# A change to a kernel

A Trainium2 kernel in Tile for eight cores. Each change is traced through the code before it is run; then its result is given, and at the end why.

## The inputs

From the reference program:

~~~python
kernel_name = 'mk_xattn_ffn_d1_seqx_r4_b990bf'
~~~

The reference program's inputs, by name, type and shape, before any split over the cores:

~~~text
x: bfloat16 [4, 512, 512]
ctx_2048: bfloat16 [4, 1024, 512]
L0_xattn_Wq: bfloat16 [512, 512]
L0_xattn_Wg: bfloat16 [512, 512]
L0_xattn_bg: bfloat16 [512]
L0_xattn_Wkv: bfloat16 [1024, 512]
L0_xattn_Wo: bfloat16 [512, 512]
L0_ffn_Wr: bfloat16 [512, 8]
L0_ffn_We: bfloat16 [8, 512, 512]
L0_ffn_be: bfloat16 [8, 512]
~~~

## The kernel

This version passes the check below.

~~~python
import contextlib
from concourse import bass, mybir
from concourse.libnrt import (
    PhysicalAddress,
    get_dma_mask_from_physical,
    logical_to_physical_core_id,
)
BF = mybir.dt.bfloat16
F32 = mybir.dt.float32
AF = mybir.ActivationFunctionType
ALU = mybir.AluOpType
WARM = 24
WARM2 = 6
EPS2_HI = 134.0 * 2.0**-26
def input_shard_spec():
    return {
        "x": (("core_a", "core_b"), "hbm", None),
        "ctx_2048": (("core_a", "core_b"), "hbm", None),
    }
def kernel(tc, ins, outs):
    ET = mybir.EngineType
    with tc.manual_schedule(engines={ET.PE, ET.Activation, ET.DVE, ET.SP, ET.Pool}):
        _body(tc, ins, outs)
def _body(tc, ins, outs):
    nc = tc.nc
    out = outs[0]
    x, ctx = ins["x"], ins["ctx_2048"]
    Wq, Wg, bg = ins["L0_xattn_Wq"], ins["L0_xattn_Wg"], ins["L0_xattn_bg"]
    Wkv, Wo = ins["L0_xattn_Wkv"], ins["L0_xattn_Wo"]
    Wr, We, be = ins["L0_ffn_Wr"], ins["L0_ffn_We"], ins["L0_ffn_be"]
    groups = [list(range(8))]
    with (
        tc.sbuf_pool(name="const", bufs=1) as cp,
        tc.sbuf_pool(name="work", bufs=2) as wp,
        tc.psum_pool(name="ps", bufs=4) as pp,
        contextlib.ExitStack() as es,
    ):
        def mm_tile(shape, name):
            return pp.tile(shape, F32, tag="mm", bufs=4, name=name)
        def tp_tile(shape, name, dt=BF):
            return pp.tile(shape, dt, tag="tp", bufs=2, name=name)
        wkT = cp.tile([128, 4, 512], BF, name="wkT")
        wvT = cp.tile([128, 4, 512], BF, name="wvT")
        wqT = cp.tile([128, 4, 512], BF, name="wqT")
        wgT = cp.tile([128, 4, 512], BF, name="wgT")
        xT = cp.tile([128, 4, 256], BF, name="xT")
        woT = cp.tile([128, 4, 512], BF, name="woT")
        ctxT = cp.tile([128, 4, 512], BF, name="ctxT")
        ctx_sb = cp.tile([128, 4, 512], BF, name="ctx_sb")
        x_sb = cp.tile([128, 2, 512], BF, name="x_sb")
        wo_sb = cp.tile([128, 4, 512], BF, name="wo_sb")
        we_sb = [cp.tile([128, 4, 512], BF, name=f"we_sb{e}") for e in range(8)]
        wr_sb = cp.tile([128, 4, 8], BF, name="wr_sb")
        be_sb = cp.tile([16, 512], BF, name="be_sb")
        bg4 = cp.tile([4, 128], BF, name="bg4")
        def rows(ap):
            return ap.rearrange("(j p) d -> p j d", p=128)
        def load_T(dst, src, r0, r1, d0=0):
            nc.sync.dma_start(out=dst[:, :, d0 : d0 + r1 - r0], in_=src[r0:r1, :], transpose=True)
        ctx_r = rows(ctx[0])
        nc.sync.dma_start(out=ctx_sb[:, 0:2, :], in_=ctx_r[:, 0:2, :])
        load_T(wkT, Wkv, 0, 256)
        load_T(wkT, Wkv, 256, 512, 256)
        nc.sync.dma_start(out=ctx_sb[:, 2:4, :], in_=ctx_r[:, 2:4, :])
        load_T(wvT, Wkv, 512, 1024)
        load_T(wqT, Wq, 0, 512)
        load_T(wgT, Wg, 0, 512)
        load_T(xT, x[0], 0, 256)
        load_T(woT, Wo, 0, 512)
        nc.sync.dma_start(out=wo_sb[:], in_=rows(Wo))
        def load_expert(e, after=None):
            ld = nc.sync.dma_start(out=we_sb[e][:], in_=rows(We[e]))
            if after is not None:
                tc.add_manual_dep(
                    ld.ins, after.ins.name,
                    mybir.DependencyInfo(mybir.DependencyClass.Sync, mybir.DependencyReason.DATA),
                    reason="the exchange goes first on the DMA engines")
        ident = cp.tile([128, 128], BF, name="ident")
        ones = cp.tile([128, 128], BF, name="ones")
        mhalf = cp.tile([128, 1], F32, name="mhalf")
        nc.vector.memset(ones[:], 1.0)
        nc.vector.memset(mhalf[:], -0.5)
        nc.gpsimd.affine_select(
            out=ident[:], in_=ones[:], compare_op=ALU.is_equal, fill=0.0, base=0,
            pattern=[[-1, 128]], channel_multiplier=1,
        )
        bd = cp.tile([128, 4, 128], BF, name="bd")
        ksc = cp.tile([128, 64], BF, name="ksc")
        nc.vector.memset(bd[:], 0.0)
        nc.vector.memset(ksc[:], 0.0)
        va = [cp.tile([128, 16, 33], BF, name=f"va{s}") for s in range(4)]
        for s in range(4):
            nc.gpsimd.memset(va[s][:, :, 32:33], 1.0)
        nmean_w = cp.tile([128, 128], BF, name="nmean_w")
        nc.vector.memset(nmean_w[:], -1.0 / 512.0)
        mean_w = cp.tile([128, 1], BF, name="mean_w")
        nc.vector.memset(mean_w[:], 1.0 / 512.0)
        wrx = cp.tile([128, 4, 18], BF, name="wrx")
        nc.vector.memset(wrx[:, :, 8:9], 1.0 / 512.0)
        nc.vector.memset(wrx[:, :, 17:18], 0.0)
        eps_parts = []
        for i, v in enumerate((EPS2_HI, 2e-6 - EPS2_HI)):
            ep_ = cp.tile([1, 32], BF, name=f"eps_part{i}")
            nc.vector.memset(ep_[:], v)
            eps_parts.append(ep_)
        nc.gpsimd.memset(be_sb[:], 0.0)
        nc.sync.dma_start(out=be_sb[0:8, :], in_=be[:, :])
        sel = cp.tile([16, 8, 128], BF, name="sel")
        nc.gpsimd.tensor_copy(out=sel[:], in_=ident[0:16, 8:16].unsqueeze(2).to_broadcast([16, 8, 128]))
        nc.gpsimd.dma_start(out=wr_sb[:], in_=rows(Wr))
        nc.gpsimd.dma_start(out=bg4[:], in_=bg.rearrange("(g p) -> g p", p=128))
        warm = mm_tile([128, 128], "warm")
        for _ in range(WARM):
            nc.tensor.matmul(warm[:], lhsT=ones[:], rhs=ones[:], start=True, stop=True)
        dve_pid = nc.vector.partition_id()
        def evac(eng, dst, src):
            if eng == "v":
                nc.vector.tensor_copy(out=dst, in_=src)
            else:
                nc.scalar.copy(out=dst, in_=src)
        def transpose_rows(src, dst, eng):
            ps = tp_tile([128, 4, 128], "tp_ps")
            for dt in range(4):
                nc.tensor.transpose(ps[:, dt, :], src[:, dt * 128 : dt * 128 + 128], ident[:])
            evac(eng, dst, ps[:])
        chunks = [(0, 0, 256), (0, 256, 256), (1, 0, 256), (1, 256, 128), (1, 384, 64), (1, 448, 64)]
        kva = cp.tile([128, 8, 132], BF, name="kva")
        allr = [cp.tile([128, 7, n], BF, name=f"allr{c}") for c, (t, f0, n) in enumerate(chunks)]
        kvpool = tc.psum_pool(name="kvpool", bufs=1)
        kp_ = kvpool.__enter__()
        kvps = kp_.tile([128, 4, 33], F32, name="kvps")
        def k_mm(s, kp=None, f0=0, n=512):
            kp = kp or mm_tile([128, 512], "kp")
            for dt in range(4):
                nc.tensor.matmul(
                    kp[:, f0 : f0 + n], lhsT=ctxT[:, dt, s * 128 : s * 128 + 128], rhs=wkT[:, dt, f0 : f0 + n],
                    start=dt == 0, stop=dt == 3)
            return kp
        def k_exp(kp):
            ek = wp.tile([128, 512], BF, name="ek")
            nc.scalar.activation(ek[:], kp[:], AF.Exp)
            return ek
        def k_ev(kp):
            return k_phi(kp, k_exp(kp))
        def k_phi(kp, ek):
            rk = wp.tile([128, 512], BF, name="rk")
            nc.vector.tensor_scalar(out=rk[:], in0=ek[:], scalar1=1.0, scalar2=None, op0=ALU.min)
            kf = wp.tile([128, 512], BF, name="kf", bufs=4)
            nc.vector.scalar_tensor_tensor(out=kf[:], in0=kp[:], scalar=0.0, in1=rk[:], op0=ALU.max, op1=ALU.add)
            return kf
        def v_tile(s):
            vp = mm_tile([128, 16, 32], "vp")
            for dt in range(4):
                nc.tensor.matmul(vp[:], lhsT=ctxT[:, dt, s * 128 : s * 128 + 128], rhs=wvT[:, dt, :], start=dt == 0, stop=dt == 3)
            nc.scalar.copy(out=va[s][:, :, 0:32], in_=vp[:])
        def kv_acc(s, kf):
            for g in range(4):
                for j in range(4):
                    h = 4 * g + j
                    nc.tensor.matmul(
                        kvps[32 * j : 32 * j + 32, g, :], lhsT=kf[:, h * 32 : h * 32 + 32], rhs=va[s][:, h, :],
                        start=(s == 0 and g == 0), stop=(s == 3), skip_group_check=True,
                    )
        def stats(src):
            st = wp.tile([128, 6], F32, name="bn_st")
            nc.vector.bn_stats(out=st[:], in_=src)
            mv = wp.tile([128, 2], F32, name="bn_mv")
            nc.vector.bn_aggr(out=mv[:], in_=st[:])
            return mv
        def rstd(mv):
            ve = wp.tile([128, 1], F32, name="bn_ve")
            nc.gpsimd.tensor_scalar_add(ve[:], mv[:, 1:2], 1e-5)
            rs = wp.tile([128, 1], F32, name="bn_rs")
            nc.gpsimd.tensor_tensor(out=rs[:], in0=ve[:], in1=mhalf[:], op=ALU.pow)
            return rs
        xns = []
        def normalize(t):
            xn = wp.tile([128, 512], BF, name="xn")
            nc.vector.tensor_scalar(out=xn[:], in0=x_sb[:, t, :], scalar1=mvs_x[t][:, 0:1], scalar2=rss_x[t][:], op0=ALU.subtract, op1=ALU.mult)
            xns.append(xn)
        transpose_rows(ctx_sb[:, 0, :], ctxT[:, :, 0:128], "v")
        transpose_rows(ctx_sb[:, 1, :], ctxT[:, :, 128:256], "a")
        nc.scalar.dma_start(out=x_sb[:], in_=rows(x[0]))
        for _ in range(WARM2):
            nc.tensor.matmul(warm[:], lhsT=ones[:], rhs=ones[:], start=True, stop=True)
        kp0 = k_mm(0, None, 0, 256)
        kp1 = k_mm(1, None, 0, 256)
        k_mm(0, kp0, 256, 256)
        ek0 = k_exp(kp0)
        transpose_rows(ctx_sb[:, 2, :], ctxT[:, :, 256:384], "v")
        transpose_rows(ctx_sb[:, 3, :], ctxT[:, :, 384:512], "v")
        k_mm(1, kp1, 256, 256)
        ek1 = k_exp(kp1)
        kf0 = k_phi(kp0, ek0)
        kp2 = k_mm(2)
        ek2 = k_exp(kp2)
        kf1 = k_phi(kp1, ek1)
        kp3 = k_mm(3)
        ek3 = k_exp(kp3)
        mvs_x, rss_x, nmx = [], [], []
        for t in range(2):
            mvs_x.append(stats(x_sb[:, t, :]))
            rss_x.append(rstd(mvs_x[t]))
            nm = wp.tile([128, 1], F32, name="nmx")
            nc.gpsimd.tensor_scalar(out=nm[:], in0=mvs_x[t][:, 0:1], scalar1=-1.0, scalar2=None, op0=ALU.mult)
            nmx.append(nm)
        kf2 = k_phi(kp2, ek2)
        v_tile(0)
        normalize(0)
        kf3 = k_phi(kp3, ek3)
        normalize(1)
        v_tile(1)
        kv_acc(0, kf0)
        cps = tp_tile([128, 8], "cps", F32)
        for dt in range(4):
            nc.tensor.matmul(cps[:], lhsT=nmean_w[:], rhs=wr_sb[:, dt, :], start=dt == 0, stop=dt == 3)
        wrc = wp.tile([128, 4, 8], F32, name="wrc")
        nc.vector.tensor_tensor(
            out=wrc[:], in0=wr_sb[:], in1=cps[:].unsqueeze(1).to_broadcast([128, 4, 8]), op=ALU.add)
        nc.vector.tensor_copy(out=wrx[:, :, 0:8], in_=wrc[:])
        nc.vector.tensor_tensor(out=wrx[:, :, 9:17], in0=wrc[:], in1=wrx[:, :, 0:8], op=ALU.subtract)
        bgT = cp.tile([128, 4], F32, name="bgT")
        bps = tp_tile([128, 4], "bps")
        nc.tensor.transpose(bps[:], bg4[:], ident[0:4, 0:4])
        nc.scalar.mul(bgT[:], bps[:], 0.5)
        xnT = cp.tile([128, 4, 256], BF, name="xnT")
        v_tile(2)
        kv_acc(1, kf1)
        transpose_rows(xns[0][:], xnT[:, :, 0:128], "v")
        transpose_rows(xns[1][:], xnT[:, :, 128:256], "v")
        xcs = []
        for t in range(2):
            xc = wp.tile([128, 512], BF, name="xc")
            nc.scalar.activation(xc[:], x_sb[:, t, :], AF.Identity, bias=nmx[t][:], scale=1.0)
            xcs.append(xc)
        v_tile(3)
        kv_acc(2, kf2)
        qf = cp.tile([128, 4, 256], BF, name="qf")
        th = cp.tile([128, 4, 256], BF, name="th")
        def q_proj(g2):
            qp = mm_tile([128, 2, 256], "qp")
            for gg in range(2):
                g = g2 * 2 + gg
                for dt in range(4):
                    nc.tensor.matmul(qp[:, gg, :], lhsT=wqT[:, dt, g * 128 : g * 128 + 128], rhs=xnT[:, dt, :], start=dt == 0, stop=dt == 3)
            return qp
        def q_exp(qp):
            eq = wp.tile([128, 2, 256], BF, name="eq")
            nc.scalar.activation(eq[:], qp[:], AF.Exp)
            return eq
        def q_phi(g2, qp, eq):
            rq = wp.tile([128, 2, 256], BF, name="rq")
            nc.vector.tensor_scalar(out=rq[:], in0=eq[:], scalar1=1.0, scalar2=None, op0=ALU.min)
            nc.vector.scalar_tensor_tensor(out=qf[:, 2 * g2 : 2 * g2 + 2, :], in0=qp[:], scalar=0.0, in1=rq[:], op0=ALU.max, op1=ALU.add)
        def g_mm(g2, ggs, gp=None):
            gp = gp or mm_tile([128, 2, 256], "gp")
            for gg in ggs:
                for dt in range(4):
                    nc.tensor.matmul(
                        gp[:, gg, :], lhsT=wgT[:, dt, (g2 * 2 + gg) * 128 : (g2 * 2 + gg) * 128 + 128], rhs=xnT[:, dt, :],
                        start=dt == 0, stop=dt == 3)
            return gp
        def g_tanh(g2, gp):
            for gg in range(2):
                g = g2 * 2 + gg
                nc.scalar.activation(th[:, g, :], gp[:, gg, :], AF.Tanh, bias=bgT[:, g : g + 1], scale=0.5)
        def g_proj(g2):
            g_tanh(g2, g_mm(g2, [0, 1]))
        woc = cp.tile([128, 4, 512], BF, name="woc")
        def center(g, eng):
            if eng == "a":
                nc.scalar.activation(woc[:, g, :], woT[:, g, :], AF.Identity, bias=ncm[:, g, :], scale=1.0)
            else:
                e = nc.vector if eng == "v" else nc.gpsimd
                e.tensor_scalar(out=woc[:, g, :], in0=woT[:, g, :], scalar1=ws[:, g, 8:9], scalar2=None, op0=ALU.subtract)
        qp0 = q_proj(0)
        eq0 = q_exp(qp0)
        kv_acc(3, kf3)
        kvc = cp.tile([128, 4, 33], BF, name="kvc")
        nc.vector.tensor_copy(out=kvc[:], in_=kvps[:])
        kvpool.__exit__(None, None, None)
        cc = es.enter_context(tc.collective(
            replica_groups=groups, shared_outs=[kva[:]] + [a[:] for a in allr], sems=1 + len(chunks)))
        inc = cc.remote_dma_broadcast_einops(
            kva[:], kvc[:].rearrange("p g e -> p (g e)"), remote_sem=cc.sems[0], repeat="R p f -> S p R f")
        cc.wait_inc(cc.sems[0], inc, acquire=[kva[:]])
        load_expert(0, cc.last_trigger)
        for e in range(1, 8):
            load_expert(e)
        qp1 = q_proj(1)
        eq1 = q_exp(qp1)
        q_phi(0, qp0, eq0)
        wms = tp_tile([128, 4, 18], "wms", F32)
        for g in range(4):
            for o in range(4):
                nc.tensor.matmul(
                    wms[:, g, :], lhsT=wo_sb[:, o, g * 128 : g * 128 + 128], rhs=wrx[:, o, :],
                    start=g == 0 and o == 0, stop=o == 3, skip_group_check=True)
        ws = cp.tile([128, 4, 9], F32, name="ws")
        wow = cp.tile([128, 4, 18], BF, name="wow")
        ncm = cp.tile([128, 4, 1], F32, name="ncm")
        nc.vector.tensor_reduce(
            out=ws[:], in_=wms[:].rearrange("p g (k c) -> p g c k", k=2), axis=mybir.AxisListType.X, op=ALU.add)
        nc.gpsimd.tensor_scalar(out=ncm[:], in0=ws[:, :, 8:9], scalar1=-1.0, scalar2=None, op0=ALU.mult)
        nc.gpsimd.tensor_copy(out=wow[:, :, 0:9], in_=ws[:])
        nc.gpsimd.tensor_tensor(out=wow[:, :, 9:18], in0=ws[:], in1=wow[:, :, 0:9], op=ALU.subtract)
        center(0, "p")
        center(1, "a")
        g_proj(0)
        q_phi(1, qp1, eq1)
        center(3, "p")
        kvs = cp.tile([128, 4, 33], BF, name="kvs")
        pair = (dve_pid // 2) * 2
        nc.vector.tensor_tensor(
            out=kvs[:].rearrange("p g e -> p (g e)"), in0=kva[:, bass.ds(pair, 1), :].rearrange("p o f -> p (o f)"),
            in1=kva[:, bass.ds(pair + 1, 1), :].rearrange("p o f -> p (o f)"), op=ALU.add)
        for j in range(4):
            p = slice(32 * j, 32 * j + 32)
            nc.vector.tensor_scalar(
                out=ksc[p, j : j + 61 : 20], in0=kvs[p, :, 32:33].rearrange("p g o -> p (g o)"),
                scalar1=2.0, scalar2=None, op0=ALU.mult)
        for j in range(4):
            p = slice(32 * j, 32 * j + 32)
            evac("v", bd[p, :, 32 * j : 32 * j + 32], kvs[p, :, 0:32])
        g_proj(1)
        oppool = tc.psum_pool(name="oppool", bufs=1)
        op_ = oppool.__enter__()
        ops = [op_.tile([128, 512], F32, name=f"op{t}") for t in range(2)]
        agT = [cp.tile([128, 4, 128], BF, name=f"agT{t}") for t in range(2)]
        dns = [tp_tile([128, 16], "dn", F32) for t in range(2)]
        for t in range(2):
            for i, ep_ in enumerate(eps_parts):
                nc.tensor.matmul(dns[t][:], lhsT=ones[0:1, :], rhs=ep_[:, 0:16], start=i == 0, stop=False)
        zx = [wp.tile([128, 512], BF, name=f"zx{t}") for t in range(2)]
        def recip_z(t):
            for g in range(4):
                nc.tensor.matmul(dns[t][:], lhsT=qf[:, g, t * 128 : t * 128 + 128], rhs=ksc[:, g * 16 : g * 16 + 16], start=False, stop=g == 3)
            zr = wp.tile([128, 16], BF, name="zr")
            with nc.allow_low_precision("z is a matmul operand"):
                nc.vector.reciprocal(out=zr[:], in_=dns[t][:])
            zrs.append(zr)
        def spread_z(t):
            (nc.vector.tensor_copy, nc.scalar.copy)[t](
                out=zx[t][:].rearrange("p (h e) -> p h e", e=32),
                in_=zrs[t][:].unsqueeze(2).to_broadcast([128, 16, 32]))
        zrs = []
        tgs = []
        def att_num(t):
            ts = slice(t * 128, t * 128 + 128)
            num = mm_tile([128, 4, 128], "num")
            for g in range(4):
                nc.tensor.matmul(num[:, g, :], lhsT=bd[:, g, :], rhs=qf[:, g, ts], start=True, stop=True)
            tg = wp.tile([128, 4, 128], F32, name="tg")
            for g in range(0, 4, 2):
                nc.vector.scalar_tensor_tensor(
                    out=tg[:, g : g + 2, :], in0=th[:, g : g + 2, ts], scalar=1.0, in1=num[:, g : g + 2, :], op0=ALU.add, op1=ALU.mult)
            tgs.append(tg)
        def att_z(t):
            zb = mm_tile([128, 4, 128], "zb")
            for g in range(4):
                nc.tensor.matmul(zb[:, g, :], lhsT=zx[t][:, g * 128 : g * 128 + 128], rhs=ident[:], start=True, stop=True)
            for g in range(0, 4, 2):
                nc.vector.tensor_tensor(
                    out=agT[t][:, g : g + 2, :], in0=tgs[t][:, g : g + 2, :], in1=zb[:, g : g + 2, :], op=ALU.mult)
        x2ps = [op[:].rearrange("p (o s) -> p o s", s=128) for op in ops]
        def x_part(t):
            for o in range(4):
                nc.tensor.matmul(
                    x2ps[t][:, o, :], lhsT=xcs[t][:, o * 128 : o * 128 + 128], rhs=ident[:],
                    start=o == 0, stop=False, skip_group_check=True)
        x2Ts, lgs, rss, lgps, sqs = {}, {}, {}, {}, {}
        def lg_x(t):
            lgps[t] = tp_tile([128, 18], "lg", F32)
            for dt in range(4):
                nc.tensor.matmul(
                    lgps[t][:], lhsT=xT[:, dt, t * 128 : t * 128 + 128], rhs=wrx[:, dt, :], start=dt == 0, stop=False)
        def lg_a(t):
            for g in range(4):
                nc.tensor.matmul(lgps[t][:], lhsT=agT[t][:, g, :], rhs=wow[:, g, :], start=False, stop=g == 3)
        def o_proj(t, eng):
            for h in range(2):
                for o in range(4):
                    for g in (2 * h, 2 * h + 1):
                        nc.tensor.matmul(
                            x2ps[t][:, o, :], lhsT=woc[:, g, o * 128 : o * 128 + 128], rhs=agT[t][:, g, :],
                            start=False, stop=g == 3, skip_group_check=True)
            x2T = wp.tile([128, 4, 128], BF, name="x2T")
            evac(eng, x2T[:], x2ps[t])
            x2Ts[t] = x2T
        def square(t):
            sq = wp.tile([128, 4, 128], BF, name="sq")
            nc.vector.tensor_tensor(out=sq[:], in0=x2Ts[t][:], in1=x2Ts[t][:], op=ALU.mult)
            sqs[t] = sq
        def var(t):
            vps = tp_tile([128, 1], "vps", F32)
            for o in range(4):
                nc.tensor.matmul(vps[:], lhsT=sqs[t][:, o, :], rhs=mean_w[:], start=o == 0, stop=o == 3)
            ve = wp.tile([128, 1], F32, name="bn_ve")
            nc.vector.tensor_scalar_add(ve[:], vps[:], 1e-5)
            rs = wp.tile([128, 1], F32, name="bn_rs")
            nc.gpsimd.tensor_tensor(out=rs[:], in0=ve[:], in1=mhalf[:], op=ALU.pow)
            rss[t] = rs
        def residual(t):
            for o in range(4):
                nc.tensor.matmul(
                    ops[t][:, o * 128 : o * 128 + 128], lhsT=x2Ts[t][:, o, :], rhs=ident[:],
                    start=o == 0, stop=False, skip_group_check=True)
        recip_z(0)
        recip_z(1)
        spread_z(0)
        spread_z(1)
        att_num(0)
        x_part(0)
        x_part(1)
        att_z(0)
        att_num(1)
        att_z(1)
        center(2, "a")
        lg_x(0)
        lg_x(1)
        gts, gbs = {}, {}
        def router(t):
            lg = wp.tile([128, 9], F32, name="lgs")
            nc.vector.tensor_reduce(
                out=lg[:], in_=lgps[t][:].rearrange("p (k c) -> p c k", k=2), axis=mybir.AxisListType.X, op=ALU.add)
            lgs[t] = lg
            lg = lgs[t][:, 0:8]
            m8 = wp.tile([128, 8], F32, name="m8")
            nc.vector.max(out=m8[:], in_=lg)
            lc = wp.tile([128, 8], F32, name="lc")
            nc.vector.tensor_scalar(out=lc[:], in0=lg, scalar1=m8[:, 0:1], scalar2=None, op0=ALU.subtract)
            yield
            nc.vector.memset(m8[:, 2:8], 3.0e38)
            mr = wp.tile([128, 8], F32, name="mr")
            nc.vector.match_replace(out=mr[:], in_to_replace=m8[:], in_values=lg, imm_value=-3.0e38)
            yield
            rs = rss[t]
            ex = wp.tile([128, 8], F32, name="ex")
            nc.scalar.activation(ex[:], lc[:], AF.Exp, scale=rs[:])
            yield
            ge = wp.tile([128, 8], F32, name="ge")
            sm = wp.tile([128, 1], F32, name="sm")
            nc.vector.scalar_tensor_tensor(out=ge[:], in0=mr[:], scalar=-2.9e38, in1=ex[:], op0=ALU.is_lt, op1=ALU.mult, accum_out=sm[:])
            rsm = wp.tile([128, 1], F32, name="rsm")
            nc.vector.reciprocal(out=rsm[:], in_=sm[:])
            g16 = wp.tile([128, 16], BF, name="g16")
            gt = wp.tile([128, 8], F32, name="gt")
            nc.vector.tensor_scalar(out=g16[:, 0:8], in0=ge[:], scalar1=rsm[:], scalar2=None, op0=ALU.mult)
            nc.vector.tensor_scalar(out=g16[:, 8:16], in0=ge[:], scalar1=rsm[:], scalar2=rs[:], op0=ALU.mult, op1=ALU.mult)
            if t == 0:
                nc.vector.tensor_scalar(out=gt[:], in0=ge[:], scalar1=rsm[:], scalar2=rs[:], op0=ALU.mult, op1=ALU.mult)
            gts[t], gbs[t] = gt, g16
            yield
        def gates_tr(t):
            gtp = tp_tile([16, 128], "gtp")
            nc.tensor.transpose(gtp[:], gbs[t][:], ident[:])
            gT = wp.tile([16, 128], BF, name="gT")
            nc.scalar.copy(out=gT[:], in_=gtp[:])
            gTs[t] = gT
        def bias_acc(t):
            nc.tensor.matmul(ops[t][:], lhsT=gTs[t][:], rhs=be_sb[:], start=False, stop=False, skip_group_check=True)
        gTs, gbcs, gxs = {}, [cp.tile([128, 8, 128], BF, name=f"gbc{t}") for t in range(2)], {}
        def spread(t, h):
            gp = tp_tile([128, 4, 128], "gbp", F32)
            for e in range(4):
                nc.tensor.matmul(gp[:, e, :], lhsT=sel[:, 4 * h + e, :], rhs=gTs[t][:], start=True, stop=True)
            nc.scalar.copy(out=gbcs[t][:, 4 * h : 4 * h + 4, :], in_=gp[:])
        def scale_in(t, e):
            gx = wp.tile([128, 4, 128], BF, name="gx", bufs=12)
            nc.vector.tensor_tensor(
                out=gx[:], in0=x2Ts[t][:], in1=gbcs[t][:, e, :].unsqueeze(1).to_broadcast([128, 4, 128]), op=ALU.mult)
            gxs[t, e] = gx
        def acc_mm(t, e, f0=0, n=512):
            for dt in range(4):
                nc.tensor.matmul(
                    ops[t][:, f0 : f0 + n], lhsT=gxs[t, e][:, dt, :], rhs=we_sb[e][:, dt, f0 : f0 + n],
                    start=False, stop=(e == 7 and dt == 3), skip_group_check=True)
        res = [cp.tile([128, n], BF, name=f"res{c}") for c, (t, f0, n) in enumerate(chunks)]
        chain = []
        def exp_mm(e, between=None):
            ep = mm_tile([128, 512], "ep")
            for dt in range(4):
                if dt == 2 and between is not None:
                    between()
                nc.tensor.matmul(ep[:], lhsT=x2Ts[0][:, dt, :], rhs=we_sb[e][:, dt, :], start=dt == 0, stop=dt == 3)
            return ep
        def exp_evac(e, ep):
            acc = wp.tile([128, 512], F32, name="acc", bufs=3)
            if e == 0:
                nc.vector.tensor_scalar(out=acc[:], in0=ep[:], scalar1=gts[0][:, 0:1], scalar2=None, op0=ALU.mult)
            else:
                nc.vector.scalar_tensor_tensor(
                    out=acc[:], in0=ep[:], scalar=gts[0][:, e : e + 1], in1=chain[-1][:], op0=ALU.mult, op1=ALU.add)
            chain.append(acc)
        o_proj(0, "a")
        lg_a(0)
        r0, r1 = router(0), router(1)
        next(r0)
        next(r0)
        square(0)
        o_proj(1, "a")
        lg_a(1)
        next(r1)
        ep0 = exp_mm(0, lambda: var(0))
        square(1)
        next(r1)
        next(r0)
        residual(0)
        var(1)
        next(r0)
        ep1 = exp_mm(1)
        gates_tr(0)
        next(r1)
        residual(1)
        exp_evac(0, ep0)
        next(r1)
        ep2 = exp_mm(2)
        bias_acc(0)
        spread(0, 1)
        exp_evac(1, ep1)
        gates_tr(1)
        ep3 = exp_mm(3)
        scale_in(0, 4)
        scale_in(0, 5)
        bias_acc(1)
        spread(1, 0)
        scale_in(0, 6)
        scale_in(0, 7)
        exp_evac(2, ep2)
        acc_mm(0, 4)
        spread(1, 1)
        acc1 = wp.tile([128, 256], F32, name="acc1")
        nc.scalar.activation(acc1[:], ops[1][:, 256:512], AF.Identity, bias=lgs[1][:, 8:9], scale=1.0)
        exp_evac(3, ep3)
        acc_mm(0, 5)
        acc_mm(0, 6)
        acc_mm(0, 7)
        for e in range(4):
            scale_in(1, e)
        for c in range(2):
            f = slice(256 * c, 256 * c + 256)
            nc.vector.scalar_tensor_tensor(
                out=res[c][:], in0=ops[0][:, f], scalar=lgs[0][:, 8:9], in1=chain[-1][:, f], op0=ALU.add, op1=ALU.add)
        for e in range(4, 8):
            scale_in(1, e)
        for e in range(8):
            acc_mm(1, e, 0, 256)
        nc.vector.tensor_scalar(out=res[2][:], in0=ops[1][:, 0:256], scalar1=lgs[1][:, 8:9], scalar2=None, op0=ALU.add)
        for c in range(3, len(chunks)):
            _, f0, n = chunks[c]
            ep = mm_tile([128, n], "epl")
            for e in range(8):
                for dt in range(4):
                    nc.tensor.matmul(
                        ep[:], lhsT=gxs[1, e][:, dt, :], rhs=we_sb[e][:, dt, f0 : f0 + n],
                        start=(e == 0 and dt == 0), stop=(e == 7 and dt == 3))
            nc.vector.tensor_tensor(out=res[c][:], in0=ep[:], in1=acc1[:, f0 - 256 : f0 - 256 + n], op=ALU.add)
        for arm in tc.SwitchCoreId([mybir.EngineType.Pool], n=512):
            rank = arm.logical % 8
            root = logical_to_physical_core_id(arm.logical - rank, arm.node_id_4, trn_type="TRN2")
            pa = PhysicalAddress.from_phys(root, node_id=arm.node_id_4)
            if rank:
                mask = get_dma_mask_from_physical(arm.pa.phys, root)
                for c in range(len(chunks)):
                    cc.remote_dma(allr[c][:, rank - 1, :], res[c][:], remote_sem=cc.sems[1 + c],
                                  pid=pa.pnc, routing_id=pa.rid, dma_engine_mask=mask)
            else:
                cc.wait_entry_barrier(synchronizes=[a[:] for a in allr])
                masks = [
                    get_dma_mask_from_physical(
                        logical_to_physical_core_id(arm.logical + r, arm.node_id_4, trn_type="TRN2"), root)
                    for r in range(1, 8)
                ]
                tot = sum(bin(m).count("1") for m in masks)
                for c in range(len(chunks)):
                    cc.wait_inc(cc.sems[1 + c], tot, acquire=[allr[c][:]])
        es.close()
        o_r = out.rearrange("b (h t p) f -> p (b h) t f", h=2, t=2, p=128)
        pid = nc.partition_id()
        with tc.If(pid == 0):
            for c, (t, f0, n) in enumerate(chunks):
                nc.sync.dma_start(out=o_r[:, 0, t, f0 : f0 + n], in_=res[c][:])
                nc.sync.dma_start(out=o_r[:, 1:8, t, f0 : f0 + n], in_=allr[c][:])
        oppool.__exit__(None, None, None)
~~~

## The check

Each version is built for the chip and then run in the instruction-level simulator with its race detector on. The run must end, and the outputs must be finite and agree with the reference within bounds. A version can fail by a data race, a semaphore race, a deadlock, NaN or inf, wrong values, a read of memory that it has not written, or a refusal by the build. The simulator fills memory that was never written with NaN and refuses most reads of bytes that still belong to an earlier tile. Tile gives a tile its slot at its first write; tiles of one tag take their slots in the order in which the code first writes them, while other ready work may be reordered; a deadlock over slots is found when the kernel is built.

## Change 1, to the kernel above

~~~diff
--- before.py
+++ after.py
@@ -63,9 +63,9 @@
         load_T(wkT, Wkv, 256, 512, 256)
         nc.sync.dma_start(out=ctx_sb[:, 2:4, :], in_=ctx_r[:, 2:4, :])
         load_T(wvT, Wkv, 512, 1024)
+        load_T(xT, x[0], 0, 256)
         load_T(wqT, Wq, 0, 512)
         load_T(wgT, Wg, 0, 512)
-        load_T(xT, x[0], 0, 256)
         load_T(woT, Wo, 0, 512)
         nc.sync.dma_start(out=wo_sb[:], in_=rows(Wo))
         def load_expert(e, after=None):
@@ -86,8 +86,11 @@
         )
         bd = cp.tile([128, 4, 128], BF, name="bd")
         ksc = cp.tile([128, 64], BF, name="ksc")
+        nc.vector.memset(ksc[:], 0.0)
         nc.vector.memset(bd[:], 0.0)
-        nc.vector.memset(ksc[:], 0.0)
+        eps_p = cp.tile([2, 32], BF, name="eps_p")
+        nc.vector.memset(eps_p[:], 2e-6 - EPS2_HI)
+        nc.vector.memset(eps_p[0:1, :], EPS2_HI)
         va = [cp.tile([128, 16, 33], BF, name=f"va{s}") for s in range(4)]
         for s in range(4):
             nc.gpsimd.memset(va[s][:, :, 32:33], 1.0)
@@ -98,17 +101,15 @@
         wrx = cp.tile([128, 4, 18], BF, name="wrx")
         nc.vector.memset(wrx[:, :, 8:9], 1.0 / 512.0)
         nc.vector.memset(wrx[:, :, 17:18], 0.0)
-        eps_parts = []
-        for i, v in enumerate((EPS2_HI, 2e-6 - EPS2_HI)):
-            ep_ = cp.tile([1, 32], BF, name=f"eps_part{i}")
-            nc.vector.memset(ep_[:], v)
-            eps_parts.append(ep_)
         nc.gpsimd.memset(be_sb[:], 0.0)
         nc.sync.dma_start(out=be_sb[0:8, :], in_=be[:, :])
+        nc.gpsimd.dma_start(out=wr_sb[:], in_=rows(Wr))
+        nc.gpsimd.dma_start(out=bg4[:], in_=bg.rearrange("(g p) -> g p", p=128))
+        nc.gpsimd.dma_start(out=x_sb[:], in_=rows(x[0]))
+        hsel = cp.tile([16, 16, 32], BF, name="hsel")
+        nc.gpsimd.tensor_copy(out=hsel[:], in_=ident[0:16, 0:16].unsqueeze(2).to_broadcast([16, 16, 32]))
         sel = cp.tile([16, 8, 128], BF, name="sel")
         nc.gpsimd.tensor_copy(out=sel[:], in_=ident[0:16, 8:16].unsqueeze(2).to_broadcast([16, 8, 128]))
-        nc.gpsimd.dma_start(out=wr_sb[:], in_=rows(Wr))
-        nc.gpsimd.dma_start(out=bg4[:], in_=bg.rearrange("(g p) -> g p", p=128))
         warm = mm_tile([128, 128], "warm")
         for _ in range(WARM):
             nc.tensor.matmul(warm[:], lhsT=ones[:], rhs=ones[:], start=True, stop=True)
@@ -161,26 +162,43 @@
                         kvps[32 * j : 32 * j + 32, g, :], lhsT=kf[:, h * 32 : h * 32 + 32], rhs=va[s][:, h, :],
                         start=(s == 0 and g == 0), stop=(s == 3), skip_group_check=True,
                     )
-        def stats(src):
+        mv = cp.tile([128, 2, 2], F32, name="mv")
+        mr3 = cp.tile([128, 2, 3], BF, name="mr3")
+        xcT = cp.tile([128, 4, 256], BF, name="xcT")
+        xnT = cp.tile([128, 4, 256], BF, name="xnT")
+        def stats(t):
             st = wp.tile([128, 6], F32, name="bn_st")
-            nc.vector.bn_stats(out=st[:], in_=src)
-            mv = wp.tile([128, 2], F32, name="bn_mv")
-            nc.vector.bn_aggr(out=mv[:], in_=st[:])
-            return mv
-        def rstd(mv):
-            ve = wp.tile([128, 1], F32, name="bn_ve")
-            nc.gpsimd.tensor_scalar_add(ve[:], mv[:, 1:2], 1e-5)
-            rs = wp.tile([128, 1], F32, name="bn_rs")
-            nc.gpsimd.tensor_tensor(out=rs[:], in0=ve[:], in1=mhalf[:], op=ALU.pow)
-            return rs
-        xns = []
-        def normalize(t):
-            xn = wp.tile([128, 512], BF, name="xn")
-            nc.vector.tensor_scalar(out=xn[:], in0=x_sb[:, t, :], scalar1=mvs_x[t][:, 0:1], scalar2=rss_x[t][:], op0=ALU.subtract, op1=ALU.mult)
-            xns.append(xn)
+            nc.vector.bn_stats(out=st[:], in_=x_sb[:, t, :])
+            nc.vector.bn_aggr(out=mv[:, t, :], in_=st[:])
+        def mean_rstd():
+            nc.gpsimd.tensor_copy(out=mr3[:, :, 0:1], in_=mv[:, :, 0:1])
+            nc.gpsimd.tensor_tensor(out=mr3[:, :, 1:2], in0=mv[:, :, 0:1], in1=mr3[:, :, 0:1], op=ALU.subtract)
+            ve = wp.tile([128, 2, 1], F32, name="bn_ve2")
+            nc.gpsimd.tensor_scalar_add(ve[:], mv[:, :, 1:2], 1e-5)
+            with nc.allow_low_precision("rstd is a matmul operand"):
+                nc.gpsimd.tensor_tensor(
+                    out=mr3[:, :, 2:3], in0=ve[:], in1=mhalf[:].unsqueeze(1).to_broadcast([128, 2, 1]), op=ALU.pow)
+        def spread_stats():
+            dm = wp.tile([128, 6, 128], BF, name="dm")
+            nc.vector.tensor_tensor(
+                out=dm[:], in0=ident[:].unsqueeze(1).to_broadcast([128, 6, 128]),
+                in1=mr3[:].rearrange("p t k -> p (t k)").unsqueeze(2).to_broadcast([128, 6, 128]), op=ALU.mult)
+            sp = tp_tile([128, 2, 2, 128], "sp", F32)
+            for t in range(2):
+                for i in range(2):
+                    nc.tensor.matmul(sp[:, t, 0, :], lhsT=ones[:], rhs=dm[:, 3 * t + i, :], start=i == 0, stop=i == 1)
+                nc.tensor.matmul(sp[:, t, 1, :], lhsT=ones[:], rhs=dm[:, 3 * t + 2, :], start=True, stop=True)
+            rb = wp.tile([128, 2, 128], BF, name="rb")
+            nc.scalar.copy(out=rb[:], in_=sp[:, :, 1, :])
+            return sp, rb
+        def normalize(t, sp, rb):
+            ts = slice(t * 128, t * 128 + 128)
+            nc.vector.tensor_tensor(
+                out=xcT[:, :, ts], in0=xT[:, :, ts], in1=sp[:, t, 0, :].unsqueeze(1).to_broadcast([128, 4, 128]), op=ALU.subtract)
+            nc.vector.tensor_tensor(
+                out=xnT[:, :, ts], in0=xcT[:, :, ts], in1=rb[:, t, :].unsqueeze(1).to_broadcast([128, 4, 128]), op=ALU.mult)
         transpose_rows(ctx_sb[:, 0, :], ctxT[:, :, 0:128], "v")
         transpose_rows(ctx_sb[:, 1, :], ctxT[:, :, 128:256], "a")
-        nc.scalar.dma_start(out=x_sb[:], in_=rows(x[0]))
         for _ in range(WARM2):
             nc.tensor.matmul(warm[:], lhsT=ones[:], rhs=ones[:], start=True, stop=True)
         kp0 = k_mm(0, None, 0, 256)
@@ -192,25 +210,30 @@
         k_mm(1, kp1, 256, 256)
         ek1 = k_exp(kp1)
         kf0 = k_phi(kp0, ek0)
+        stats(0)
         kp2 = k_mm(2)
         ek2 = k_exp(kp2)
         kf1 = k_phi(kp1, ek1)
+        stats(1)
+        mean_rstd()
         kp3 = k_mm(3)
         ek3 = k_exp(kp3)
-        mvs_x, rss_x, nmx = [], [], []
-        for t in range(2):
-            mvs_x.append(stats(x_sb[:, t, :]))
-            rss_x.append(rstd(mvs_x[t]))
-            nm = wp.tile([128, 1], F32, name="nmx")
-            nc.gpsimd.tensor_scalar(out=nm[:], in0=mvs_x[t][:, 0:1], scalar1=-1.0, scalar2=None, op0=ALU.mult)
-            nmx.append(nm)
         kf2 = k_phi(kp2, ek2)
         v_tile(0)
-        normalize(0)
         kf3 = k_phi(kp3, ek3)
-        normalize(1)
         v_tile(1)
         kv_acc(0, kf0)
+        bgT = cp.tile([128, 4], F32, name="bgT")
+        bps = tp_tile([128, 4], "bps")
+        nc.tensor.transpose(bps[:], bg4[:], ident[0:4, 0:4])
+        nc.scalar.mul(bgT[:], bps[:], 0.5)
+        v_tile(2)
+        kv_acc(1, kf1)
+        sp, rb = spread_stats()
+        normalize(0, sp, rb)
+        normalize(1, sp, rb)
+        v_tile(3)
+        kv_acc(2, kf2)
         cps = tp_tile([128, 8], "cps", F32)
         for dt in range(4):
             nc.tensor.matmul(cps[:], lhsT=nmean_w[:], rhs=wr_sb[:, dt, :], start=dt == 0, stop=dt == 3)
@@ -219,27 +242,11 @@
             out=wrc[:], in0=wr_sb[:], in1=cps[:].unsqueeze(1).to_broadcast([128, 4, 8]), op=ALU.add)
         nc.vector.tensor_copy(out=wrx[:, :, 0:8], in_=wrc[:])
         nc.vector.tensor_tensor(out=wrx[:, :, 9:17], in0=wrc[:], in1=wrx[:, :, 0:8], op=ALU.subtract)
-        bgT = cp.tile([128, 4], F32, name="bgT")
-        bps = tp_tile([128, 4], "bps")
-        nc.tensor.transpose(bps[:], bg4[:], ident[0:4, 0:4])
-        nc.scalar.mul(bgT[:], bps[:], 0.5)
-        xnT = cp.tile([128, 4, 256], BF, name="xnT")
-        v_tile(2)
-        kv_acc(1, kf1)
-        transpose_rows(xns[0][:], xnT[:, :, 0:128], "v")
-        transpose_rows(xns[1][:], xnT[:, :, 128:256], "v")
-        xcs = []
-        for t in range(2):
-            xc = wp.tile([128, 512], BF, name="xc")
-            nc.scalar.activation(xc[:], x_sb[:, t, :], AF.Identity, bias=nmx[t][:], scale=1.0)
-            xcs.append(xc)
-        v_tile(3)
-        kv_acc(2, kf2)
         qf = cp.tile([128, 4, 256], BF, name="qf")
         th = cp.tile([128, 4, 256], BF, name="th")
-        def q_proj(g2):
-            qp = mm_tile([128, 2, 256], "qp")
-            for gg in range(2):
+        def q_mm(g2, ggs, qp=None):
+            qp = qp or mm_tile([128, 2, 256], "qp")
+            for gg in ggs:
                 g = g2 * 2 + gg
                 for dt in range(4):
                     nc.tensor.matmul(qp[:, gg, :], lhsT=wqT[:, dt, g * 128 : g * 128 + 128], rhs=xnT[:, dt, :], start=dt == 0, stop=dt == 3)
@@ -260,12 +267,8 @@
                         gp[:, gg, :], lhsT=wgT[:, dt, (g2 * 2 + gg) * 128 : (g2 * 2 + gg) * 128 + 128], rhs=xnT[:, dt, :],
                         start=dt == 0, stop=dt == 3)
             return gp
-        def g_tanh(g2, gp):
-            for gg in range(2):
-                g = g2 * 2 + gg
-                nc.scalar.activation(th[:, g, :], gp[:, gg, :], AF.Tanh, bias=bgT[:, g : g + 1], scale=0.5)
-        def g_proj(g2):
-            g_tanh(g2, g_mm(g2, [0, 1]))
+        def g_tanh(g, gp):
+            nc.scalar.activation(th[:, g, :], gp[:, g % 2, :], AF.Tanh, bias=bgT[:, g : g + 1], scale=0.5)
         woc = cp.tile([128, 4, 512], BF, name="woc")
         def center(g, eng):
             if eng == "a":
@@ -273,8 +276,7 @@
             else:
                 e = nc.vector if eng == "v" else nc.gpsimd
                 e.tensor_scalar(out=woc[:, g, :], in0=woT[:, g, :], scalar1=ws[:, g, 8:9], scalar2=None, op0=ALU.subtract)
-        qp0 = q_proj(0)
-        eq0 = q_exp(qp0)
+        qp0 = q_mm(0, [0])
         kv_acc(3, kf3)
         kvc = cp.tile([128, 4, 33], BF, name="kvc")
         nc.vector.tensor_copy(out=kvc[:], in_=kvps[:])
@@ -287,7 +289,9 @@
         load_expert(0, cc.last_trigger)
         for e in range(1, 8):
             load_expert(e)
-        qp1 = q_proj(1)
+        q_mm(0, [1], qp0)
+        eq0 = q_exp(qp0)
+        qp1 = q_mm(1, [0, 1])
         eq1 = q_exp(qp1)
         q_phi(0, qp0, eq0)
         wms = tp_tile([128, 4, 18], "wms", F32)
@@ -306,7 +310,10 @@
         nc.gpsimd.tensor_tensor(out=wow[:, :, 9:18], in0=ws[:], in1=wow[:, :, 0:9], op=ALU.subtract)
         center(0, "p")
         center(1, "a")
-        g_proj(0)
+        gp0 = g_mm(0, [0, 1])
+        g_tanh(0, gp0)
+        g_tanh(1, gp0)
+        gp1 = g_mm(1, [0])
         q_phi(1, qp1, eq1)
         center(3, "p")
         kvs = cp.tile([128, 4, 33], BF, name="kvs")
@@ -322,52 +329,50 @@
         for j in range(4):
             p = slice(32 * j, 32 * j + 32)
             evac("v", bd[p, :, 32 * j : 32 * j + 32], kvs[p, :, 0:32])
-        g_proj(1)
         oppool = tc.psum_pool(name="oppool", bufs=1)
         op_ = oppool.__enter__()
         ops = [op_.tile([128, 512], F32, name=f"op{t}") for t in range(2)]
-        agT = [cp.tile([128, 4, 128], BF, name=f"agT{t}") for t in range(2)]
-        dns = [tp_tile([128, 16], "dn", F32) for t in range(2)]
-        for t in range(2):
-            for i, ep_ in enumerate(eps_parts):
-                nc.tensor.matmul(dns[t][:], lhsT=ones[0:1, :], rhs=ep_[:, 0:16], start=i == 0, stop=False)
-        zx = [wp.tile([128, 512], BF, name=f"zx{t}") for t in range(2)]
-        def recip_z(t):
-            for g in range(4):
-                nc.tensor.matmul(dns[t][:], lhsT=qf[:, g, t * 128 : t * 128 + 128], rhs=ksc[:, g * 16 : g * 16 + 16], start=False, stop=g == 3)
-            zr = wp.tile([128, 16], BF, name="zr")
+        agT = cp.tile([128, 4, 256], BF, name="agT")
+        def recip_z():
+            dn = tp_tile([128, 2, 16], "dn", F32)
+            nc.tensor.matmul(
+                dn[:].rearrange("p t h -> p (t h)"), lhsT=ones[0:2, :], rhs=eps_p[:], start=True, stop=False, skip_group_check=True)
+            for t in range(2):
+                for g in range(4):
+                    nc.tensor.matmul(
+                        dn[:, t, :], lhsT=qf[:, g, t * 128 : t * 128 + 128], rhs=ksc[:, g * 16 : g * 16 + 16],
+                        start=False, stop=g == 3, skip_group_check=True)
+            zr = wp.tile([128, 2, 16], BF, name="zr")
             with nc.allow_low_precision("z is a matmul operand"):
-                nc.vector.reciprocal(out=zr[:], in_=dns[t][:])
-            zrs.append(zr)
-        def spread_z(t):
-            (nc.vector.tensor_copy, nc.scalar.copy)[t](
-                out=zx[t][:].rearrange("p (h e) -> p h e", e=32),
-                in_=zrs[t][:].unsqueeze(2).to_broadcast([128, 16, 32]))
-        zrs = []
-        tgs = []
-        def att_num(t):
-            ts = slice(t * 128, t * 128 + 128)
-            num = mm_tile([128, 4, 128], "num")
-            for g in range(4):
-                nc.tensor.matmul(num[:, g, :], lhsT=bd[:, g, :], rhs=qf[:, g, ts], start=True, stop=True)
-            tg = wp.tile([128, 4, 128], F32, name="tg")
-            for g in range(0, 4, 2):
-                nc.vector.scalar_tensor_tensor(
-                    out=tg[:, g : g + 2, :], in0=th[:, g : g + 2, ts], scalar=1.0, in1=num[:, g : g + 2, :], op0=ALU.add, op1=ALU.mult)
-            tgs.append(tg)
-        def att_z(t):
-            zb = mm_tile([128, 4, 128], "zb")
-            for g in range(4):
-                nc.tensor.matmul(zb[:, g, :], lhsT=zx[t][:, g * 128 : g * 128 + 128], rhs=ident[:], start=True, stop=True)
-            for g in range(0, 4, 2):
-                nc.vector.tensor_tensor(
-                    out=agT[t][:, g : g + 2, :], in0=tgs[t][:, g : g + 2, :], in1=zb[:, g : g + 2, :], op=ALU.mult)
+                nc.vector.reciprocal(out=zr[:], in_=dn[:])
+            return zr
+        def transpose_z(zr):
+            zps = tp_tile([16, 2, 128], "zps")
+            for t in range(2):
+                nc.tensor.transpose(zps[:, t, :], zr[:, t, :], ident[:])
+            zT = wp.tile([16, 256], BF, name="zT")
+            nc.scalar.copy(out=zT[:], in_=zps[:].rearrange("h t s -> h (t s)"))
+            return zT
+        def att_num(h):
+            num = mm_tile([128, 2, 256], "num")
+            for gg in range(2):
+                nc.tensor.matmul(num[:, gg, :], lhsT=bd[:, 2 * h + gg, :], rhs=qf[:, 2 * h + gg, :], start=True, stop=True)
+            return num
+        def att_gate(h, num):
+            tg = wp.tile([128, 2, 256], F32, name="tg")
+            nc.vector.scalar_tensor_tensor(
+                out=tg[:], in0=th[:, 2 * h : 2 * h + 2, :], scalar=1.0, in1=num[:], op0=ALU.add, op1=ALU.mult)
+            return tg
+        def att_zb(h, zT):
+            zb = mm_tile([128, 2, 256], "zb")
+            for gg in range(2):
+                g = 2 * h + gg
+                nc.tensor.matmul(
+                    zb[:, gg, :], lhsT=hsel[:, 4 * g : 4 * g + 4, :].rearrange("k h e -> k (h e)"), rhs=zT[:], start=True, stop=True)
+            return zb
+        def att_z(h, tg, zb):
+            nc.vector.tensor_tensor(out=agT[:, 2 * h : 2 * h + 2, :], in0=tg[:], in1=zb[:], op=ALU.mult)
         x2ps = [op[:].rearrange("p (o s) -> p o s", s=128) for op in ops]
-        def x_part(t):
-            for o in range(4):
-                nc.tensor.matmul(
-                    x2ps[t][:, o, :], lhsT=xcs[t][:, o * 128 : o * 128 + 128], rhs=ident[:],
-                    start=o == 0, stop=False, skip_group_check=True)
         x2Ts, lgs, rss, lgps, sqs = {}, {}, {}, {}, {}
         def lg_x(t):
             lgps[t] = tp_tile([128, 18], "lg", F32)
@@ -376,20 +381,20 @@
                     lgps[t][:], lhsT=xT[:, dt, t * 128 : t * 128 + 128], rhs=wrx[:, dt, :], start=dt == 0, stop=False)
         def lg_a(t):
             for g in range(4):
-                nc.tensor.matmul(lgps[t][:], lhsT=agT[t][:, g, :], rhs=wow[:, g, :], start=False, stop=g == 3)
-        def o_proj(t, eng):
-            for h in range(2):
-                for o in range(4):
-                    for g in (2 * h, 2 * h + 1):
-                        nc.tensor.matmul(
-                            x2ps[t][:, o, :], lhsT=woc[:, g, o * 128 : o * 128 + 128], rhs=agT[t][:, g, :],
-                            start=False, stop=g == 3, skip_group_check=True)
+                nc.tensor.matmul(lgps[t][:], lhsT=agT[:, g, t * 128 : t * 128 + 128], rhs=wow[:, g, :], start=False, stop=g == 3)
+        def o_proj(t, h):
+            for o in range(4):
+                for g in (2 * h, 2 * h + 1):
+                    nc.tensor.matmul(
+                        x2ps[t][:, o, :], lhsT=woc[:, g, o * 128 : o * 128 + 128], rhs=agT[:, g, t * 128 : t * 128 + 128],
+                        start=g == 0 and o == 0, stop=g == 3, skip_group_check=True)
+        def add_x(t):
             x2T = wp.tile([128, 4, 128], BF, name="x2T")
-            evac(eng, x2T[:], x2ps[t])
+            nc.vector.tensor_tensor(out=x2T[:], in0=x2ps[t], in1=xcT[:, :, t * 128 : t * 128 + 128], op=ALU.add)
             x2Ts[t] = x2T
         def square(t):
             sq = wp.tile([128, 4, 128], BF, name="sq")
-            nc.vector.tensor_tensor(out=sq[:], in0=x2Ts[t][:], in1=x2Ts[t][:], op=ALU.mult)
+            nc.scalar.activation(sq[:], x2Ts[t][:], AF.Square)
             sqs[t] = sq
         def var(t):
             vps = tp_tile([128, 1], "vps", F32)
@@ -405,19 +410,24 @@
                 nc.tensor.matmul(
                     ops[t][:, o * 128 : o * 128 + 128], lhsT=x2Ts[t][:, o, :], rhs=ident[:],
                     start=o == 0, stop=False, skip_group_check=True)
-        recip_z(0)
-        recip_z(1)
-        spread_z(0)
-        spread_z(1)
-        att_num(0)
-        x_part(0)
-        x_part(1)
-        att_z(0)
-        att_num(1)
-        att_z(1)
+        zr = recip_z()
+        num0 = att_num(0)
+        tg0 = att_gate(0, num0)
+        zT = transpose_z(zr)
+        g_tanh(2, gp1)
+        g_mm(1, [1], gp1)
+        g_tanh(3, gp1)
         center(2, "a")
+        zb0 = att_zb(0, zT)
+        att_z(0, tg0, zb0)
+        num1 = att_num(1)
+        tg1 = att_gate(1, num1)
+        zb1 = att_zb(1, zT)
         lg_x(0)
         lg_x(1)
+        o_proj(0, 0)
+        o_proj(1, 0)
+        att_z(1, tg1, zb1)
         gts, gbs = {}, {}
         def router(t):
             lg = wp.tile([128, 9], F32, name="lgs")
@@ -492,13 +502,15 @@
                 nc.vector.scalar_tensor_tensor(
                     out=acc[:], in0=ep[:], scalar=gts[0][:, e : e + 1], in1=chain[-1][:], op0=ALU.mult, op1=ALU.add)
             chain.append(acc)
-        o_proj(0, "a")
+        o_proj(0, 1)
+        add_x(0)
         lg_a(0)
         r0, r1 = router(0), router(1)
         next(r0)
         next(r0)
         square(0)
-        o_proj(1, "a")
+        o_proj(1, 1)
+        add_x(1)
         lg_a(1)
         next(r1)
         ep0 = exp_mm(0, lambda: var(0))
~~~

### Trace

1. Hunks in order.
 - `load_T(xT…)` moves ahead of `wqT` and `wgT` on the SP queue.
 - `eps_p` [2,32] replaces the two [1,32] `eps_parts`; the `ksc` and `bd` memsets swap.
 - `wr_sb`, `bg4` and now `x_sb` load from the Pool queue; `hsel` [16,16,32] is new.
 - `stats` and `normalize` are rewritten and `mean_rstd` and `spread_stats` are new, with `mv`, `mr3`, `xcT`, `xnT`, `dm`, `rb`, and `sp` (tag "tp"); the ACT load of `x_sb` is removed.
 - The call order changes; `cps`/`wrx` now follow `kv_acc(2)`; `xns`, `xcs` and `nmx` go.
 - `q_proj` becomes `q_mm`; `g_tanh` takes one g; `gp1` is filled in two halves.
 - `dn`, `zps`, `num` and `zb` are reshaped; `agT` becomes one tile; `x_part` is replaced by `add_x`; `square` moves to ACT.
 - `o_proj` is split by h, with a new start flag.

2. Names. The removed names include `eps_parts`, `xns`, `xcs`, `nmx`, `mvs_x`, `rss_x`, `zx`, `zrs`, `tgs`, `dns`, `q_proj` and `g_proj`. Their uses sat in `normalize`, `x_part`, `recip_z`, `spread_z`, `att_*` and the call lists, all replaced. `rss` belongs to `var` and is still filled there. `agT[t]` became `agT[:, g, t * 128 : …]` in both `lg_a` and `o_proj`. No dangling name is left.

3. Who fills `mr3` before `dm` reads it? `bn_aggr(out=mv[:, t, :])` runs for t=0 and 1, both before `mean_rstd()`. That writes columns 0:1 (mean high part), 1:2 (fp32 mean minus high part) and 2:3 (rstd) for both t. All six values per partition exist. The operands are SBUF, so Pool is legal, and each core reads its own partitions. `pow` into bf16 stands under `allow_low_precision`.

4. Does `sp` hold the right rows? `dm[k, c, n] = ident[k,n] * mr3[k,c]`, so `ones.T @ dm` gives `mr3[n,c]` on every partition. For t=0: c=0 with start, c=1 added, into `sp[:,0,0,:]`; c=2 with start into `sp[:,0,1,:]`. For t=1: c=3, 4, then 5. The tile is 2·2·128 fp32 = 2048 bytes, one bank. Could a later start damage an earlier sum? The Trainium skill's PSUM page says `first_mm` clears bits over the bank and not the data, and each mean group is finished before the next start. The sums survive.

5. `sp` is read by ACT (`rb`) and by DVE (`normalize`). Two engines reading one bank at once is a collision by that same page. Both accesses are to one tile, and Tile serializes same-bank pairs of two engines within a tensor. Each `normalize` instruction has one PSUM input at most. The suspicion ends there.

6. Layout: `xT[p, dt, s]` holds features on partitions and tokens along s; the mean varies with s, which is the broadcast used. `xcT` is thus x minus mean, transposed, and `xnT` is that times rstd. rstd is now rounded to bf16, a relative error of about 2^-9, comparable to the bf16 rounding of `xnT` itself. That perturbs q and the gate slightly; the router's own projection of x still uses `xT` with the split `wrx`.

7. `eps_p`: the whole [2,32] is set to 2e-6 − EPS2_HI, then row 0 to EPS2_HI, both starting at partition 0. `ones[0:2,:]` as lhsT sums the two rows, the old total. The first matmul covers all 32 columns of `dn` with start, setting their bits; the eight later matmuls have `start=False` and add. `skip_group_check` is given on all of them, and `reciprocal` reads the finished tile.

8. z path. `zr[:, t, :]` is [128,16]; its transpose is [16,128], and `zps` is bf16, matching the input. Runs of 128 are even, so the pairwise word write is aligned. `hsel[k,h,e]` is 1 for k=h, so for group g output row m takes `zT[4g + m//32]`. `ksc` places head j of group g at column 20g+j, which is column 4g+j of group g's 16. These agree, at g=0 and at g=3 (rows 12 to 15).

9. mm slots, four. Written order: warm, kp0, kp1, kp2, kp3, vp0 to vp3, qp0, qp1, gp0, gp1, num0, zb0, num1, zb1, ep0. kp3 follows warm's last use. vp0 needs kp0 freed by `k_phi(kp0)`, issued earlier; vp3 needs kp3 freed by `kf3`, also earlier. With qp0, qp1, gp0 and gp1 live, num0 needs `q_phi(0)`, zb0 needs `q_phi(1)`, num1 needs `g_tanh(1, gp0)`; all are issued before. zb1 can use num0's slot after `tg0`, or gp1's after `g_tanh(3)`. No cycle.

10. Is there a cycle round gp1? PE does half 0, then `g_tanh(2)` on ACT, then half 1 on PE, then `g_tanh(3)`. ACT has the `zT` copy first; it waits on PE transposes, which wait on DVE `reciprocal`, issued before `tg0`. PE's half 1 follows those transposes. The chain runs forward only. Half 1's start clears bits but leaves half 0's data, already read.

11. tp slots, two. Order: four tp_ps, bps, sp, cps, wms, dn, zps, lg0, lg1, vps. cps needs bps freed by `nc.scalar.mul`; wms needs sp freed by `normalize(1)`; dn needs cps; zps needs wms freed by its reduce; lg0 needs dn freed by `reciprocal`; lg1 needs zps freed by the `zT` copy. vps of `var(0)` needs lg0, freed by the first `next(r0)`. All releases come earlier in the text.

12. `o_proj`: `start=g == 0 and o == 0` clears the op bank once. o=0, g=1 adds; o=1, g=0 finds clear bits and overwrites; o=3 likewise. The h=1 call has g=2 and 3, no start, and adds on set bits. Each op tile has its own bank. `x_part` formerly opened the bank; now this does. `add_x` reads one PSUM and one SBUF operand. `residual` restarts the bank only after `x2T` is made, and that read precedes it.

13. `agT`: `att_z(0)` writes groups 0:2 before `o_proj(·,0)` reads them; `att_z(1)` writes 2:4 before `o_proj(·,1)` and `lg_a`. `center(2,"a")` precedes the h=1 calls. th[2] and th[3] precede `att_gate(1)`.

14. PSUM pools: 4+2+1, then 4+2+2 = 8 banks after `kvpool` exits, as sized by the pools. SBUF growth is a few KiB against similar removals. The `x_sb` load does not cast, and its reader is `stats`, ordered by Tile. Collective lines are unaltered.

15. No place traced leads to a failure. The riskiest new access is the opening of the op banks by `o_proj`, closed by `start=g == 0 and o == 0` with clear bits elsewhere. The remaining doubt is the bf16 rstd against unseen bounds. The forecast is a pass.

Verdict before the run: it passes the check (chance of passing: 85 in 100).

### Result

The version passed the check.

## Why change 1 passed

A near version read memory that it had not written, or went out of bounds:

~~~text
concourse.bass_interp.WorkerFailure: Worker process crashed during simulation: 1 (exit code 1), 2 (exit code 1), 3 (exit code 1), 4 (exit code 1), 5 (exit code 1), 6 (exit code 1), 7 (exit code 1), 8 (exit code 1)
Worker 1 raised RuntimeError: Attempt to read data for sbuf tensor bd_148 (id: 31) accessed memory that's partially uninitialized
(The other workers' errors are in this exception's `raised`, and on stderr.)
~~~

From that version to this one (the hunks that bear on the fault; 3 others are left out):

~~~diff
--- before.py
+++ after.py
@@ -84,12 +85,11 @@
             pattern=[[-1, 128]], channel_multiplier=1,
         )
-        mask = cp.tile([128, 128], BF, name="mask")
-        nc.vector.memset(mask[:], 0.0)
-        for j in range(4):
-            nc.vector.memset(mask[32 * j : 32 * j + 32, 32 * j : 32 * j + 32], 1.0)
         bd = cp.tile([128, 4, 128], BF, name="bd")
-        ksb = cp.tile([128, 4, 128], BF, name="ksb")
-        eps2 = cp.tile([128, 1], F32, name="eps2")
-        nc.vector.memset(eps2[:], 2e-6)
+        ksc = cp.tile([128, 64], BF, name="ksc")
+        nc.vector.memset(ksc[:], 0.0)
+        nc.vector.memset(bd[:], 0.0)
+        eps_p = cp.tile([2, 32], BF, name="eps_p")
+        nc.vector.memset(eps_p[:], 2e-6 - EPS2_HI)
+        nc.vector.memset(eps_p[0:1, :], EPS2_HI)
         va = [cp.tile([128, 16, 33], BF, name=f"va{s}") for s in range(4)]
         for s in range(4):
@@ -320,7 +322,9 @@
             out=kvs[:].rearrange("p g e -> p (g e)"), in0=kva[:, bass.ds(pair, 1), :].rearrange("p o f -> p (o f)"),
             in1=kva[:, bass.ds(pair + 1, 1), :].rearrange("p o f -> p (o f)"), op=ALU.add)
-        nc.vector.scalar_tensor_tensor(
-            out=ksb[:], in0=kvs[:, :, 32:33].to_broadcast([128, 4, 128]), scalar=2.0,
-            in1=mask[:].unsqueeze(1).to_broadcast([128, 4, 128]), op0=ALU.mult, op1=ALU.mult)
+        for j in range(4):
+            p = slice(32 * j, 32 * j + 32)
+            nc.vector.tensor_scalar(
+                out=ksc[p, j : j + 61 : 20], in0=kvs[p, :, 32:33].rearrange("p g o -> p (g o)"),
+                scalar1=2.0, scalar2=None, op0=ALU.mult)
         for j in range(4):
             p = slice(32 * j, 32 * j + 32)
@@ -330,21 +334,43 @@
         ops = [op_.tile([128, 512], F32, name=f"op{t}") for t in range(2)]
         agT = cp.tile([128, 4, 256], BF, name="agT")
-        def att_mm(w, h, name):
-            ps = mm_tile([128, 2, 256], name)
+        def recip_z():
+            dn = tp_tile([128, 2, 16], "dn", F32)
+            nc.tensor.matmul(
+                dn[:].rearrange("p t h -> p (t h)"), lhsT=ones[0:2, :], rhs=eps_p[:], start=True, stop=False, skip_group_check=True)
+            for t in range(2):
+                for g in range(4):
+                    nc.tensor.matmul(
+                        dn[:, t, :], lhsT=qf[:, g, t * 128 : t * 128 + 128], rhs=ksc[:, g * 16 : g * 16 + 16],
+                        start=False, stop=g == 3, skip_group_check=True)
+            zr = wp.tile([128, 2, 16], BF, name="zr")
+            with nc.allow_low_precision("z is a matmul operand"):
+                nc.vector.reciprocal(out=zr[:], in_=dn[:])
+            return zr
+        def transpose_z(zr):
+            zps = tp_tile([16, 2, 128], "zps")
+            for t in range(2):
+                nc.tensor.transpose(zps[:, t, :], zr[:, t, :], ident[:])
+            zT = wp.tile([16, 256], BF, name="zT")
+            nc.scalar.copy(out=zT[:], in_=zps[:].rearrange("h t s -> h (t s)"))
+            return zT
+        def att_num(h):
+            num = mm_tile([128, 2, 256], "num")
             for gg in range(2):
-                nc.tensor.matmul(ps[:, gg, :], lhsT=w[:, 2 * h + gg, :], rhs=qf[:, 2 * h + gg, :], start=True, stop=True)
-            return ps
-        def att_den(h):
-            ps = att_mm(ksb, h, "den")
-            den = wp.tile([128, 2, 256], F32, name="den_sb")
-            nc.scalar.activation(den[:], ps[:], AF.Identity, bias=eps2[:], scale=1.0)
-            return den
-        def att_div(num, den):
-            az = wp.tile([128, 2, 256], BF, name="az")
-            nc.vector.tensor_tensor(out=az[:], in0=num[:], in1=den[:], op=ALU.divide)
-            return az
-        def att_gate(h, az):
+                nc.tensor.matmul(num[:, gg, :], lhsT=bd[:, 2 * h + gg, :], rhs=qf[:, 2 * h + gg, :], start=True, stop=True)
+            return num
+        def att_gate(h, num):
+            tg = wp.tile([128, 2, 256], F32, name="tg")
             nc.vector.scalar_tensor_tensor(
-                out=agT[:, 2 * h : 2 * h + 2, :], in0=th[:, 2 * h : 2 * h + 2, :], scalar=1.0, in1=az[:], op0=ALU.add, op1=ALU.mult)
+                out=tg[:], in0=th[:, 2 * h : 2 * h + 2, :], scalar=1.0, in1=num[:], op0=ALU.add, op1=ALU.mult)
+            return tg
+        def att_zb(h, zT):
+            zb = mm_tile([128, 2, 256], "zb")
+            for gg in range(2):
+                g = 2 * h + gg
+                nc.tensor.matmul(
+                    zb[:, gg, :], lhsT=hsel[:, 4 * g : 4 * g + 4, :].rearrange("k h e -> k (h e)"), rhs=zT[:], start=True, stop=True)
+            return zb
+        def att_z(h, tg, zb):
+            nc.vector.tensor_tensor(out=agT[:, 2 * h : 2 * h + 2, :], in0=tg[:], in1=zb[:], op=ALU.mult)
         x2ps = [op[:].rearrange("p (o s) -> p o s", s=128) for op in ops]
         x2Ts, lgs, rss, lgps, sqs = {}, {}, {}, {}, {}
~~~

The place that breaks most easily is `bd`. `evac("v", bd[p, :, 32 * j : 32 * j + 32], kvs[p, :, 0:32])` fills only four 32×32 diagonal blocks per group: 32 of the 128 columns on each partition. `att_num` then passes all of `bd[:, 2 * h + gg, :]` as `lhsT`, so the other 96 columns per group are read too. They must be zero, because they would mix heads. `nc.vector.memset(bd[:], 0.0)` writes them, and here it still stands just after the moved `ksc` memset.

The near version shows what that line prevents. Its removed lines clear `mask`, and no line there clears `bd`; its `att_mm` reads `w[:, 2 * h + gg, :]`, the same full width; the call that passes `bd` to it is not printed. The message names `bd_148` as "partially uninitialized", which fits exactly this. The added hunk carries both memsets. `ksc` needs its own in the same way: the strided writes fill 4 of its 64 columns on each partition, and `dn` reads all 64.

The rule, that a read of unwritten bytes is refused, comes from the check and the message.

The other rebuilt accumulations hold by code: `start=g == 0 and o == 0` opens each op bank, and the `eps_p` matmul opens all 32 columns of `dn`. The PSUM page gives clear-then-overwrite for the rest.

On a chip. No chip run of this version is shown, and a pass in the simulator leaves that open.

The trace in hindsight. Step 1 has a slip: it lists `zps` among the reshaped tiles, but the old kernel has no `zps`; nothing in the forecast rested on it. Steps 7, 9, 11 and 12 carried the forecast: the opening of `dn`, the slot orders of "mm" and "tp", and the opening of the op banks. The trace missed the place that the near run points at: step 1 mentions that "the `ksc` and `bd` memsets swap", but no later step asks who writes the off-diagonal part of `bd` or the unfilled columns of `ksc`. Step 6 left the bf16 rstd open; the pass settles it within the check's bounds. Step 14 formed no SBUF total and rested on "a few KiB"; the build accepting the kernel settles that.

To carry over. When a block-diagonal or strided operand is written in pieces that leave gaps but read whole by a matmul, check that something has written the rest of that very tile, such as a full memset ahead of the pieces, especially where a change moves or replaces nearby memsets.
